# A change to a kernel

A Trainium2 kernel in raw Bass. Each change is traced through the code before it is run; then its result is given, and at the end why.

## The kernel

This version passes the check below. Parts that the changes do not touch are left out, as marked.

~~~python
from contextlib import ExitStack
import concourse.bass as bass
import numpy as np
from concourse import mybir
ALU = mybir.AluOpType
ACT = mybir.ActivationFunctionType
AX = mybir.AxisListType
F32 = mybir.dt.float32
BF16 = mybir.dt.bfloat16
I32 = mybir.dt.int32
B, S, D = 16, 128, 128
H = 16
HD = D // H
# ... lines 14 to 17 left out
SLOT = 2 * HD
UH = H // 2
UC = UH * S
TOP = S // 8
KC = TOP - 1
NB = 128 // TOP
NT = B // NB
MB = 4
LEAD, LAG = 2, 2
EDGE = 3
LATE_LOADS = 7
# ... lines 29 to 33 left out
def bc(ap, axis, n):
    shape = list(ap.shape)
    shape.insert(axis, n)
    return ap.unsqueeze(axis).to_broadcast(shape)
def after(eng, sem, count):
    if isinstance(count, int) and count <= 0:
        return
    eng.wait_ge(sem, count)
def has(b, stages=1):
    return not isinstance(b, int) or 0 <= b < B * stages
def slots(eng, slot, stages=1):
# ... lines 45 to 91 left out
def setup_small_heads(nc, ps, sb, packs, X, dram):
    S_ps, PT_ps, O_ps, M_ps = ps
    with ExitStack() as ctx:
        def sem(what):
            return ctx.enter_context(nc.semaphore(f"setup_{what}"))
        loaded, loaded_c, filled = sem("loaded"), sem("loaded_constants"), sem("filled")
        prepared = sem("prepared")
        products_a, copied_a = sem("products_a"), sem("copied_a")
        rope_step = sem("rope_step")
        sin_done, table_ready, zeros_ready = sem("sin_done"), sem("table_ready"), sem("zeros_ready")
        bias_spread, bias_product = sem("bias_spread"), sem("bias_product")
        block = ctx.enter_context(nc.Block())
        EARLY, EARLY_CONSTANTS = 4, 3
        @block.sync
        def _(sp):
            sp.dma_start(packs["first"][:], dram["first"]).then_inc(loaded, 16)
            sp.dma_start(X[:], dram["x"].rearrange("b s d -> s b d")).then_inc(loaded, 16)
# ... lines 109 to 123 left out
        def _(pe):
            pe.wait_ge(loaded, 16 * EARLY)
            nc.tensor.matmul(M_ps[:, 0:D], sb["a_lT"][:], sb["a_k0"][:], start=True, stop=True)
            nc.tensor.matmul(M_ps[:, D:2 * D], sb["a_lT"][:], sb["a_v0"][:], start=True, stop=True)
            nc.tensor.matmul(M_ps[:, 2 * D:2 * D + 1], sb["a_k0"][:], sb["a_bl"][:], start=True, stop=True)
            nc.tensor.matmul(M_ps[:, 2 * D + 1:2 * D + 2], sb["a_v0"][:], sb["a_bl"][:], start=True, stop=True)\
                .then_inc(products_a, 1)
            pe.wait_ge(bias_spread, 1)
            nc.tensor.matmul(O_ps[:, 0:D], sb["spread"][:, 0:D], sb["a_o"][:], start=True, stop=True)\
                .then_inc(bias_product, 1)
        @block.vector
        def _(dve):
            nc.vector.memset(sb["ones"][:], 1.0).then_inc(filled, 1)
            nc.vector.memset(sb["mhalf"][:], -0.5).then_inc(filled, 1)
# ... lines 138 to 146 left out
            nc.vector.tensor_copy(sb["pos4"][:], sb["pos4_i"][:]).then_inc(filled, 1)
# ... lines 148 to 153 left out
            nc.vector.tensor_tensor(angle[:, S:S + 4 * MB].rearrange("p (m c) -> p m c", m=MB), bc(sb["pos4"][:], 2, 4),
                                    bc(sb["inv4"][:], 1, MB), ALU.mult).then_inc(table_ready, 1)
# ... lines 156 to 176 left out
            nc.vector.tensor_scalar(sb["rope"][:, 0:2, :], sb["trig"][:, :, 0:S], float(HD) ** -0.5, None, ALU.mult)\
                .then_inc(table_ready, 1)
            nc.vector.tensor_copy(sb["rope"][:, 2:4, :], sb["trig"][:, :, 0:S]).then_inc(table_ready, 1)
            for at, which, sign in ((0, 0, 1.0), (4, 0, 1.0), (8, 1, -1.0), (12, 1, 1.0)):
                nc.vector.tensor_scalar(sb["cs_table"][:, :, at:at + 4],
                                        sb["trig"][:, which, S:].rearrange("p (m c) -> p m c", m=MB), sign, None,
                                        ALU.mult).then_inc(table_ready, 1)
# ... lines 184 to 202 left out
            nc.vector.tensor_tensor(sb["a_kb"][:], M_ps[:, 2 * D:2 * D + 1], sb["a_bk"][:], ALU.add)\
                .then_inc(copied_a, 1)
            nc.vector.tensor_tensor(sb["a_vb"][:], M_ps[:, 2 * D + 1:2 * D + 2], sb["a_bv"][:], ALU.add)\
                .then_inc(copied_a, 1)
            dve.wait_ge(copied_a, 4)
            nc.vector.tensor_scalar(sb["spread"][:, 0:D], sb["ones"][:], sb["a_vb"][:], None, ALU.mult)\
                .then_inc(bias_spread, 1)
            dve.wait_ge(bias_product, 1)
            nc.vector.tensor_tensor(sb["a_bias"][:], O_ps[:, 0:D], sb["a_bo"][:], ALU.add).then_inc(prepared, 1)
            for name in ("a_qb", "e_qb"):
                nc.vector.tensor_scalar(sb[name + "s"][:], sb[name][:], float(HD) ** -0.5, None, ALU.mult)\
                    .then_inc(prepared, 1)
            dve.wait_ge(prepared, 19)
            dve.wait_ge(table_ready, 8)
TERMS = ((0, 0), (0, 1), (1, 0), (1, 1), (0, 2), (2, 0))
# ... lines 218 to 231 stand in the diff
        return stages[b // B]
    def roped(b):
        return "rope" in stage(b)
    def front(b):
        before = sum(B if "rope" in w else B // 2 for w in stages[:b // B])
# ... lines 237 to 239 left out
    def rope_fronts(b):
        return sum(B for w in stages[:b // B] if "rope" in w) + (b % B if roped(b) else 0)
    def copies(b):
        return COPIES * (b // 6 + 1)
    def tokens(b, n=1):
        return slice(b % 2 * S, (b % 2 + n) * S)
    def kv_source(b):
        w = stage(b)
        if "context" in w:
            at = b % B * S
# ... lines 250 to 253 left out
    with ExitStack() as ctx:
        def sem(what):
            return ctx.enter_context(nc.semaphore(f"{name}_{what}"))
        xt_done, xt_ready, qk_done, k_ready = sem("xt_done"), sem("xt_ready"), sem("qk_done"), sem("k_ready")
        rope_prod, rope_sum, keys_masked = sem("rope_prod"), sem("rope_sum"), sem("keys_masked")
        high_ready, rest_ready, middle_ready, low_ready = (
            sem("high_ready"), sem("rest_ready"), sem("middle_ready"), sem("low_ready"))
        rows_zeroed, stacked = sem("rows_zeroed"), [sem(f"stacked{r}") for r in range(3)]
        v_done, v_ready = sem("v_done"), sem("v_ready")
        s_done, max_ready, max_part, mt_done, mt_ready = (
            sem("s_done"), sem("max_ready"), sem("max_part"), sem("mt_done"), sem("mt_ready"))
# ... lines 265 to 267 left out
        xb_ready, y_ready, var_ready, ve_ready, nmean_ready, rstd_ready, x_new = (
            sem("xb_ready"), sem("y_ready"), sem("var_ready"), sem("ve_ready"), sem("nmean_ready"),
            sem("rstd_ready"), sem("x_new"))
# ... lines 271 to 280 stand in the diff
                for t in terms:
# ... lines 282 to 304 left out
        def _(pe):
# ... lines 306 to 356 left out
                    last = nc.tensor.transpose(xT_ps[:, k * S:(k + 1) * S], X[:, (b + k) % B, :], sb["ident"][:])
                last.then_inc(xt_done, 1)
            def queries_and_keys(b):
                w = stage(b)
                pe.wait_ge(xt_ready, b // 2 + 1)
                after(pe, k_ready, plain_fronts(b))
                after(pe, rope_prod, rope_fronts(b))
                if "context" in w and b % B == 0:
                    pe.wait_ge(w["loaded"], 16)
                if roped(b):
                    for m, which in enumerate(("q", "qr", "k", "kr")):
                        src = xT[:, b // 2 % 3, :] if which[0] == "q" else kv_source(b)
                        last = nc.tensor.matmul(QK_ps[:, m * S:(m + 1) * S], w[which][:], src[:, tokens(b)],
                                                start=True, stop=True)
                else:
                    for m, which in enumerate(("q", "k")):
                        src = xT[:, b // 2 % 3, :] if which[0] == "q" else kv_source(b)
# ... lines 374 to 381 left out
            def gates(z, t):
# ... lines 383 to 390 left out
                for k in range(3):
                    gate = bank[:, k * S:(k + 1) * S]
                    nc.tensor.matmul(gate, sb["r_w"][:, k * D:(k + 1) * D], sb["xr"][:], start=True, stop=False)
# ... lines 394 to 402 stand in the diff
                    if has(i):
# ... lines 404 to 411 left out
                        pe.wait_ge(mt_ready, i + 1)
# ... lines 413 to 424 stand in the diff
                        pe.wait_ge(xt_ready, min(t + 6, N - 2) // 2 + 1)
                        if steps:
# ... lines 427 to 430 left out
                    if has(t + 5) and not roped(t + 5) and not even:
                        if steps:
                            after(pe, gates_ready, zg)
                        queries_and_keys(t + 5)
                    if steps and has(zg):
                        gates(zg, t)
# ... lines 437 to 442 stand in the diff
                    if steps:
                        after(pe, gates_ready, zg)
# ... lines 445 to 452 left out
                if has(n):
                    nc.tensor.transpose(ONT_ps, sb["ON"][:], sb["ident"][:]).then_inc(ont_done, 1)
# ... lines 455 to 460 stand in the diff
        def _(act):
            def exps(b, u):
# ... lines 463 to 483 left out
            def gates_out(z):
                act.wait_ge(gates_done, z + 1)
                act.wait_ge(c_ready, z + 1)
                bank = gate_bank(z + 6)
# ... lines 488 to 493 stand in the diff
                if has(i):
                    exps(i, 0)
# ... lines 496 to 516 left out
                if has(t):
                    act.wait_ge(mt_done, t + 1)
                    nc.scalar.activation(sb["mT"][:, t % 2, :], mT_ps, ACT.Copy).then_inc(mt_ready, 1)
                if has(n):
                    act.wait_ge(ont_done, n + 1)
# ... lines 522 to 536 stand in the diff
                dve.wait_ge(s_done, 2 * b + g + 1)
                nc.vector.tensor_reduce(sb["mx16"][:, :, 4 * g:4 * g + 4], S_ps.rearrange("p j (e k) -> p j e k", k=S),
                                        op=ALU.max, axis=AX.X).then_inc(max_ready, 1)
# ... lines 540 to 552 left out
            def slot(t):
# ... lines 554 to 561 left out
                if has(n):
                    heads = OT_ps.rearrange("p (h c) -> p h c", h=H)
                    dve.wait_ge(ot_done, n + 1)
                    nc.vector.reciprocal(sb["rden"][:], heads[:, :, HD]).then_inc(rden_ready, 1)
                    dve.wait_ge(rden_ready, n + 1)
# ... lines 567 to 572 stand in the diff
                if has(y):
# ... lines 574 to 577 left out
                if steps and has(zg):
                    cell(zg)
                if has(t + 6) and roped(t + 6):
# ... lines 581 to 586 stand in the diff
                                               op0=ALU.add, op1=ALU.mult).then_inc(terms, 1)
# ... lines 588 to 596 left out
            for t in slots_of:
# ... lines 598 to 603 stand in the diff
                mv = mvs[b % 2]
# ... lines 605 to 610 left out
                nc.gpsimd.tensor_tensor(sb["rstd"][:], sb["ve"][:], sb["mhalf"][:], ALU.pow).then_inc(rstd_ready, 1)
                pool.wait_ge(rstd_ready, b + 1)
                pool.wait_ge(nmean_ready, b + 1)
                nc.gpsimd.tensor_scalar(X[:, b % B, :], Ys[b % 2][:], sb["nmean"][:], sb["rstd"][:], ALU.add, ALU.mult)\
                    .then_inc(x_new, 1)
            def slot(t):
# ... lines 617 to 622 stand in the diff
                        pool.wait_ge(x_new, n + 1 - B)
# ... lines 624 to 635 left out
                    nc.gpsimd.tensor_tensor(keys, keys, stage(b)["key_mask"][:, b % B:b % B + 2, :]
                                            .rearrange("p b k -> p (b k)"), ALU.mult).then_inc(keys_masked, 1)
# ... lines 638 to 646 left out
                if has(b) and t % 2:
                    pair = b // 2
                    pool.wait_ge(middle_ready, pair + 1)
                    nc.gpsimd.tensor_tensor(parts[:, pair % 2, 2:6:3, :], rest[:], parts[:, pair % 2, 1:5:3, :],
                                            ALU.subtract).then_inc(low_ready, 1)
# ... lines 652 to 657 stand in the diff
    for engine, names in engines.items():
        sem = ctx.enter_context(nc.semaphore(f"{prefix}_{engine}_events"))
# ... lines 660 to 662 left out
def routed_ffn(nc, ps_all, sb, X, late_loaded):
    SB, SLOTS = 2048, NT * 128
# ... lines 665 to 678 stand in the diff
                   "attended x1 squares2 square_sum2 mean_square2 x1n cubed0 cubed1 inner0 inner1 gated0 "
                   "gated1 slot_w x2 spread_x2_0 spread_x2_1")
        norm = {n: ctx.enter_context(nc.semaphore(f"ffn_{n}"))
# ... lines 682 to 696 stand in the diff
        rot = sb["rot"][:].rearrange("p t (h c) -> p t h c", c=HD)
# ... lines 698 to 768 stand in the diff
            for what, source in (("k", sb["roped"][:, :, D:2 * D]), ("v", qkv[:, :, 2 * D:3 * D])):
# ... lines 770 to 810 left out
                    nc.tensor.matmul(banks[4 + 2 * t + g], sb["selT"][:, t * 128:(t + 1) * 128],
                                     big[:, (2 * t + g) * 512:(2 * t + g + 1) * 512], start=True, stop=True)\
                        .then_inc(norm["scattered"], 1)
        @block.scalar
        def _(act):
            def out_of(event, bank, dst, ready):
                act.wait_ge(ev[event], nth[event])
                nc.scalar.activation(dst, bank, ACT.Copy).then_inc(ev[ready], 1)
            nc.scalar.activation(sb["d_qs"][:], sb["d_as"][:], ACT.Copy, scale=float(HW) ** -0.5)
            for c in range(PAIRS):
                nc.scalar.activation(sb["spread"][:, c * D:(c + 1) * D], sb["ones"][:], ACT.Identity,
# ... lines 822 to 844 stand in the diff
            out_of("x1n_t", banks[0][:, 0:SLOTS], sb["x1nT"][:], "x1n_sb")
# ... lines 846 to 852 left out
            for c in range(BY_VECTOR):
                act.wait_ge(norm["shift"], c + 1)
                for b in range(4 * c, 4 * c + 4):
                    nc.scalar.activation(X3[:, b, :], PT3[:, b, :], ACT.Identity, bias=sb["nshift"][:, b:b + 1],
# ... lines 857 to 878 stand in the diff
            nc.gpsimd.tensor_tensor(sb["e_bias"][:], sb["e_bias"][:], sb["e_bp"][:], ALU.add)
            nc.gpsimd.tensor_tensor(sb["d_qbs"][:], sb["d_qb"][:], sb["d_qs"][:], ALU.mult).then_inc(ev["later_biases"], 1)
# ... lines 881 to 888 left out
        def _(dve):
            def tt(out, a, b_, op, done):
# ... lines 891 to 931 stand in the diff
            dve.wait_ge(ev["tokens_ready"], nth["tokens_ready"])
            tt(sb["sq"][:], tokens[:], tokens[:], ALU.mult, "squares")
            dve.wait_ge(ev["squares"], nth["squares"])
            total(sb["ss"][:], sb["sq"][:], "square_sum")
# ... lines 936 to 941 stand in the diff
# ... lines 942 to 1052 left out
            spread = big[:, 0:SB].rearrange("p (t b d) -> p t b d", t=NT, b=NB)
            for t in range(NT):
# ... lines 1055 to 1061 stand in the diff
                                               scalar=-1.0, in1=sb["ln16"][:, FOURS[c]], op0=ALU.mult,
# ... lines 1063 to 1085 left out
def wide_head_attention(nc, ps, sb, X, xs, late_loaded):
    S_ps, PT_ps, O_ps, M_ps = ps
    bank_a, bank_b, bank_c = S_ps[:, 2, :], S_ps[:, 3, :], M_ps
    with ExitStack() as ctx:
        def sem(what):
            return ctx.enter_context(nc.semaphore(f"wide_{what}"))
# ... lines 1092 to 1102 left out
        x_new, pool_step = sem("x_new"), sem("pool_step")
# ... lines 1104 to 1203 left out
                    nc.tensor.transpose(bank_a[:, 0:S], xs[:, p, :], sb["ident"][:]).then_inc(xt_done, 1)
# ... lines 1205 to 1349 left out
                    nc.gpsimd.tensor_tensor(sb["XG"][:, 1 - p, :], one(X, r), sb["beta"][:], ALU.add)
# ... lines 1351 to 1434 left out
def decoder(nc, dram, out):
    with ExitStack() as ctx:
        def buf(name, shape, dt=F32):
            return ctx.enter_context(nc.sbuf_tensor(name, shape, dt))
        banks = ctx.enter_context(nc.psum_tensor("banks", [128, 8, 512], F32))
        ps = [banks[:, 0:4, :], banks[:, 4:6, :], banks[:, 6, :], banks[:, 7, :]]
        X = buf("X", [S, B, D])
        xs = buf("xs", [S, 2, D])
        sb, packs = {}, {}
# ... lines 1444 to 1455 left out
        for name, shape in dict(
# ... lines 1457 to 1459 left out
                kmask=[D, B, S], mhalf=[S, 1], eps=[S, 1], a_qbs=[D, 1], e_qbs=[D, 1],
                xT=[D, 2, S], ctx=[D, B * S],
                mx_left=[S, 2, UH], causal_t1=[S, S], nmean=[S, 1],
                big=[128, 2 * H * S + 128], Vx=[S, 3, 2, H * 2 * SLOT], P=[S, 2, UH, S], PT=[S, 2, UH, S],
                mx=[S, UH], mx16=[S, 2, UH], rden=[S, H], ON=[S, D], ONT=[D, S],
                XB=[S, 2, D], Y=[S, D], YN=[S, D], bn=[S, 6], mv=[S, 2], ve=[S, 1], rstd=[S, 1],
# ... lines 1466 to 1474 stand in the diff
                rot=[128, NT, 2 * D], att=[128, NT * H, KC], rmax=[128, NT * H], rsum32=[128, NT * H],
                vsum=[128, NT * D], attended=[128, NT * D], fT=[D, NT * 128], x1=[128, NT, D],
                x1nT=[D, NT * 128], slot_w=[128, NT, NB], bn16=[S, B, 6], mv16=[S, B, 2], ve16=[S, B],
                r_bf=[D, 1], r_bi=[D, 1], r_c0=[D, 1], c2=[D, S], xr=[D, S], fg=[D, S], ig=[D, S], gg=[D, S],
# ... lines 1479 to 1485 left out
        big = sb["big"][:]
# ... lines 1487 to 1495 left out
        late_loaded = ctx.enter_context(nc.semaphore("late_loaded"))
# ... lines 1497 to 1500 left out
        cross0 = dict(q=sb["b_q"], qr=sb["b_qr"], k=sb["b_k"], kr=sb["b_kr"], v=sb["b_v"], o=sb["b_o"],
                      bias=sb["b_bias"], context=sb["ctx"], loaded=context_loaded, causal=sb["causal"], causal_t=sb["causal_t"],
                      rope=sb["rope"][:].rearrange("p n s -> p (n s)"))
        cross1 = dict(q=sb["e_q"], k=sb["e_k"], v=sb["e_v"], o=sb["e_o"], qb=sb["e_qbs"], kb=sb["e_kb"],
                      qs=float(HD) ** -0.5, bias=sb["e_bias"], context=sb["ctx"], loaded=context_loaded, key_mask=sb["kmask"])
        half, last = width(LATE) // 2, width(LAST) // 2
        later_loads = [
# ... lines 1508 to 1511 left out
            (sb["kmask"][:].rearrange("p b k -> p (b k)").bitcast(I32),
             bc(dram["mask_BxS2_ik0"].rearrange("b k -> (b k)"), 0, D), late_loaded),
# ... lines 1514 to 1520 stand in the diff
        small_head_attention(nc, "layer1", banks, sb, X, [cross1], own)
        recurrence_output(nc, banks[:, 0, :], sb, X, own, out)
def constants():
    part = np.arange(128)
    ident = np.eye(128, dtype=np.float32)
# ... lines 1526 to 1532 left out
            "iota": np.tile(np.arange(TOP, dtype=np.float32), (S, 1)),
# ... lines 1534 to 1562 left out
        packed, at = np.zeros((128, width(entries)), np.float32), 0
# ... lines 1564 to 1584 left out
~~~

## The check

Each version is built for the chip and then run in the instruction-level simulator with its race detector on. The run must end, and the outputs must be finite and agree with the reference within bounds. A version can fail by a data race, a semaphore race, a deadlock, NaN or inf, wrong values, a read of memory that it has not written, or a refusal by the build. The simulator fills memory that was never written with NaN and refuses most reads of bytes that still belong to an earlier tile. The race detector takes semaphore waits and drains, with what follows from them, as order. Queue order serves between TensorE's matmuls and transposes, except in the row-tile case below; on another engine it does not order a compute instruction's write after an earlier compute instruction's read, whatever the distance. It also counts as data races, when nothing orders them, two engines on one PSUM bank and 32-partition quadrant, reads included; two matmuls from different row tiles of one tiling mode into one bank and quadrant; and two Pool instructions in which different Q7 cores both read or both write the same 16 partitions, the cores being counted from each operand's start partition. A wait on an engine's compute instruction covers its earlier compute instructions. Most reads of SBUF or PSUM bytes last written under another tensor's name are refused, padding included.

## Change 1, to the kernel above

~~~diff
--- before.py
+++ after.py
@@ -218,14 +218,15 @@
 TERMS_OF_PART = TERMS[0:1], TERMS[1:4], TERMS[4:6]
 COPIES = 16 * len(TERMS)
 SUBTRAHENDS = 3
-def small_head_attention(nc, name, banks, sb, X, stages, own_outputs=None, later_loads=None):
+def small_head_attention(nc, name, banks, sb, X, stages, own_outputs=None, later_loads=None, late_loaded=None):
     N = B * len(stages)
-    steps = own_outputs is not None
+    steps, routes = own_outputs is not None, late_loaded is not None
     S_ps, T_ps, O_ps = banks[:, 0:2, :], banks[:, 2:4, :], banks[:, 4, 0:2 * S]
     ONT_ps, xr_ps = banks[:, 4, 2 * S:3 * S], banks[:, 4, 3 * S:4 * S]
     xT_ps, V_ps = banks[:, 5, 0:2 * S], banks[:, 5, 2 * S:4 * S]
     QK_ps = banks[:, 6, :]
     OT_ps, mT_ps, Y_ps = banks[:, 7, 0:2 * S], banks[:, 7, 2 * S:2 * S + S // 2].bitcast(BF16), banks[:, 7, 3 * S:4 * S]
+    others_ps, chosen_ps = banks[:, 7, 2 * S:3 * S], xr_ps[:, 0:2 * TOP].rearrange("p (n c) -> p n c", n=2)
     xT, QK, parts, rest, Vx, terms_of = sb["xT2"], sb["QK"], sb["parts"], sb["rest"], sb["Vx"], sb["stacked"]
     probs, Ys, mvs = (sb["P"], sb["PT"]), (sb["Y"], sb["Y2"]), (sb["mv"], sb["mv2"])
     def stage(b):
@@ -271,10 +272,17 @@
         if steps:
             xr_done, xr_ready, gates_done, gates_ready, terms, c_ready = (
                 sem(n) for n in ("xr_done", "xr_ready", "gates_done", "gates_ready", "terms", "c_ready"))
+        if routes:
+            weighed, summed, weight_ready, others_done, compared, counts_ready, sel_ready, chosen_done, chosen_ready = (
+                sem(n) for n in ("weighed", "summed", "weight_ready", "others_done", "compared", "counts_ready",
+                                 "sel_ready", "chosen_done", "chosen_ready"))
+            scaled = sem("scaled")
         block = ctx.enter_context(nc.Block())
-        slots_of = range(-8, N + 6)
+        slots_of = range(-8, N + (8 if routes else 6))
         def has(b):
             return 0 <= b < N
+        def routed(b):
+            return routes and N - B <= b < N
         @block.sync
         def _(sp):
             def stack(b, terms):
@@ -394,9 +402,20 @@
                     nc.tensor.matmul(gate, sb["r_u"][:, k * D:(k + 1) * D], sb["c2"][:], start=False, stop=True)
                 nc.tensor.matmul(bank[:, 3 * S:4 * S], sb["xr"][:], sb["r_wo"][:], start=True, stop=True)\
                     .then_inc(gates_done, 1)
+            def others_spread(z):
+                pe.wait_ge(weight_ready, z + 1)
+                nc.tensor.transpose(others_ps, sb["wt"][:, z:z + 1].to_broadcast([S, S]), sb["ident"][:])\
+                    .then_inc(others_done, 1)
+            def chosen(z):
+                pe.wait_ge(sel_ready, z + 1)
+                nc.tensor.matmul(chosen_ps[:, 0, :], X[:, z, :], sb["sel"][:, z, :], start=True, stop=True)
+                nc.tensor.matmul(chosen_ps[:, 1, :], sb["amask"][:, min(z, MB - 1), :], sb["sel"][:, z, :],
+                                 start=True, stop=True).then_inc(chosen_done, 1)
             def slot(t):
                 i, o, n, y, zx, zg = t - 1, t - 2, t - 3, t - 4, t - 5, t - 6
                 even = t % 2 == 0
+                if t == N - B:
+                    after(pe, late_loaded, 16 * LATE_LOADS if routes else 0)
                 for g in range(2):
                     if has(t):
                         causal_mask(t, g, S_ps, "causal", max_ready)
@@ -413,12 +432,16 @@
                     if has(y):
                         pe.wait_ge(ont_ready, y + 1)
                         after(pe, y_ready, y)
+                    if routed(t - 7):
+                        pe.wait_ge(compared, 2 * (t - 7 - (N - B)) + 2)
                     if has(n):
                         pe.wait_ge(o_ready, n + 1)
                         for u in range(2):
                             last = nc.tensor.transpose(OT_ps[:, u * S:(u + 1) * S], sb["O"][:, u * S:(u + 1) * S],
                                                        sb["ident"][:])
                         last.then_inc(ot_done, 1)
+                    if routed(zg):
+                        others_spread(zg - (N - B))
                     if has(y):
                         nc.tensor.matmul(Y_ps, sb["ONT"][:], stage(y)["o"][:], start=True, stop=True).then_inc(out_done, 1)
                     if has(t + 2) and even:
@@ -437,6 +460,8 @@
                 if has(o):
                     if steps and has(zg):
                         pe.wait_ge(xr_ready, zg + 1)
+                    if routed(t - 8):
+                        pe.wait_ge(chosen_ready, t - 8 - (N - B) + 1)
                     values(o)
                 if has(t + 8) and even:
                     after(pe, v_ready, (t + 2) // 2 + 1)
@@ -455,6 +480,8 @@
                 if steps and has(zx):
                     pe.wait_ge(x_new, zx + 1)
                     nc.tensor.transpose(xr_ps, X[:, zx % B, :], sb["ident"][:]).then_inc(xr_done, 1)
+                if routed(t - 7):
+                    chosen(t - 7 - (N - B))
             for t in slots_of:
                 slot(t)
         @block.scalar
@@ -488,6 +515,29 @@
                 for k, (gate, bias, scale) in enumerate((("fg", "r_bf", 0.5), ("ig", "r_bi", 0.5), ("gg", "r_bc", 1.0))):
                     nc.scalar.activation(sb[gate][:], bank[:, k * S:(k + 1) * S], ACT.Tanh, bias=sb[bias][:], scale=scale)
                 nc.scalar.activation(own_outputs[:, z, :], bank[:, 3 * S:4 * S], ACT.Copy).then_inc(gates_ready, 1)
+            def chosen_out(z):
+                act.wait_ge(chosen_done, z + 1)
+                nc.scalar.activation(sb["xsu"][:, :, z * TOP:(z + 1) * TOP], chosen_ps, ACT.Copy)\
+                    .then_inc(chosen_ready, 1)
+            def later_weights(at):
+                if at == 0:
+                    act.wait_ge(late_loaded, 16 * LATE_LOADS)
+                    nc.scalar.activation(sb["c_qkv"][:, 0:D], sb["c_qkv"][:, 0:D], ACT.Copy, scale=float(HD) ** -0.5)\
+                        .then_inc(scaled, 1)
+                if at == 1:
+                    act.wait_ge(scaled, 1)
+                    nc.scalar.activation(sb["c_qkv"][:], sb["c_qkv"][:], ACT.Identity, scale=sb["c_ln1"][:])
+                if at == 2:
+                    nc.scalar.activation(sb["c_w1"][:], sb["c_w1"][:], ACT.Identity, scale=sb["c_ln2"][:])
+                if at == 3:
+                    nc.scalar.activation(sb["c_w2"][:], sb["c_w2"][:], ACT.Copy, scale=0.5)
+                if at == 4:
+                    nc.scalar.activation(sb["r_u"][:], sb["r_u"][:], ACT.Copy, scale=0.5)
+                if at == 5:
+                    nc.scalar.activation(sb["r_uo"][:], sb["r_uo"][:], ACT.Copy, scale=0.5)
+                    nc.scalar.activation(sb["r_bf"][:], sb["r_bf0"][:], ACT.Copy, scale=0.5)
+                    nc.scalar.activation(sb["r_bi"][:], sb["r_bi0"][:], ACT.Copy, scale=0.5)
+                    nc.scalar.activation(sb["r_c0"][:], sb["r_c00"][:], ACT.Copy, scale=2.0)
             def slot(t):
                 i, o, n, zx, zg = t - 1, t - 2, t - 3, t - 5, t - 6
                 even = t % 2 == 0
@@ -522,15 +572,23 @@
                     after(act, out_done, n)
                     if steps and has(zx):
                         act.wait_ge(xr_done, zx + 1)
+                    if routed(t - 7):
+                        act.wait_ge(chosen_done, t - 7 - (N - B) + 1)
                     nc.scalar.activation(sb["ONT"][:], ONT_ps, ACT.Copy).then_inc(ont_ready, 1)
                 if steps and has(zx):
                     act.wait_ge(xr_done, zx + 1)
                     nc.scalar.activation(sb["xr"][:], xr_ps, ACT.Copy).then_inc(xr_ready, 1)
+                if routed(t - 7):
+                    chosen_out(t - 7 - (N - B))
                 if has(t + 8) and even:
                     act.wait_ge(xt_done, (t + 8) // 2 + 1)
                     nc.scalar.activation(xT[:, (t + 8) // 2 % 3, :], xT_ps, ACT.Copy).then_inc(xt_ready, 1)
+                if routes:
+                    later_weights(t - (N - B + 4))
             for t in slots_of:
                 slot(t)
+            if routes:
+                act.wait_ge(chosen_ready, B)
         @block.vector
         def _(dve):
             def maxima(b, g):
@@ -567,6 +625,8 @@
                     after(dve, ont_done, n)
                     nc.vector.tensor_tensor(sb["ON"][:].rearrange("p (h c) -> p h c", h=H), heads[:, :, 0:HD],
                                             bc(sb["rden"][:], 2, HD), ALU.mult).then_inc(on_ready, 1)
+                if routed(zg):
+                    comparisons(zg - (N - B))
                 if has(t):
                     maxima(t, 1)
                     split_maxima(t)
@@ -581,6 +641,32 @@
                     dve.wait_ge(qk_done, front(t + 6) + 1)
                     after(dve, rope_sum, rope_fronts(t + 6))
                     nc.vector.tensor_tensor(sb["RP"][:], QK_ps, stage(t + 6)["rope"], ALU.mult).then_inc(rope_prod, 1)
+                if routed(zg):
+                    ranks(zg - (N - B))
+                if routed(t - 5):
+                    weights(t - 5 - (N - B))
+            def weights(z):
+                own = sb["wt"][:, z:z + 1]
+                dve.wait_ge(weighed, z + 1)
+                nc.vector.tensor_reduce(own, sb["fg"][:], op=ALU.add, axis=AX.X).then_inc(summed, 1)
+                dve.wait_ge(summed, z + 1)
+                nc.vector.tensor_scalar(own, own, sb["c_rb"][:], None, ALU.add).then_inc(weight_ready, 1)
+            def comparisons(z):
+                own = sb["wt"][:, z:z + 1]
+                dve.wait_ge(others_done, z + 1)
+                dve.wait_ge(weight_ready, z + 1)
+                after(dve, counts_ready, z)
+                nc.vector.tensor_tensor(sb["XG"][:, 0, :], others_ps, own.to_broadcast([S, S]), ALU.is_ge)\
+                    .then_inc(compared, 1)
+                nc.vector.scalar_tensor_tensor(out=sb["XG"][:, 1, :], in0=others_ps, scalar=own, in1=sb["upper"][:],
+                                               op0=ALU.is_equal, op1=ALU.mult).then_inc(compared, 1)
+            def ranks(z):
+                counts = sb["counts"][:, z, :]
+                dve.wait_ge(compared, 2 * z + 2)
+                nc.vector.tensor_reduce(counts, sb["XG"][:], op=ALU.add, axis=AX.X).then_inc(counts_ready, 1)
+                dve.wait_ge(counts_ready, z + 1)
+                nc.vector.tensor_scalar(sb["sel"][:, z, :], sb["iota"][:], counts[:, 1:2], counts[:, 0:1], ALU.add,
+                                        ALU.is_equal).then_inc(sel_ready, 1)
             def cell(z):
                 dve.wait_ge(gates_ready, z + 1)
                 nc.vector.scalar_tensor_tensor(out=sb["ca"][:], in0=sb["fg"][:], scalar=1.0, in1=sb["c2"][:],
@@ -598,6 +684,8 @@
                 slot(t)
             if steps:
                 dve.wait_ge(c_ready, B + 1)
+            if routes:
+                dve.wait_ge(sel_ready, B)
         @block.gpsimd
         def _(pool):
             def normalise(b):
@@ -617,6 +705,11 @@
                 n, v = t - 3, t - 5
                 if has(v):
                     normalise(v)
+                if routed(v):
+                    z = v - (N - B)
+                    pool.wait_ge(x_new, v + 1)
+                    after(pool, summed, z)
+                    nc.gpsimd.tensor_tensor(sb["fg"][:], X[:, z, :], sb["c_rw_row"][:], ALU.mult).then_inc(weighed, 1)
                 if has(n):
                     after(pool, y_ready, n - 1)
                     if n >= B:
@@ -652,6 +745,8 @@
             for t in slots_of:
                 slot(t)
             pool.wait_ge(x_new, N)
+            if routes:
+                pool.wait_ge(weighed, B)
 GELU_C = float(np.sqrt(2 / np.pi))
 def counted(nc, ctx, prefix, **engines):
     sems, counts = {}, {}
@@ -665,14 +760,13 @@
     with ExitStack() as ctx:
         ev, nth = counted(
             nc, ctx, "ffn",
-            tensor="spread_t0 spread_t1 spread_t2 spread_t3 biases gathered tables tokens_t masks_u selected_t qkv "
-                   "dense_mask k0 k1 k2 k3 v0 v1 v2 v3 attended_t "
+            tensor="tokens_t qkv tables selected_t "
+                   "dense_mask biases k0 k1 k2 k3 v0 v1 v2 v3 attended_t "
                    "projected x1n_t hidden0 hidden1 ff",
-            scalar="biases_spread qkv_scaled weights_scaled biases_sb xsT u_ready selT_ready exps "
+            scalar="biases_spread selT_ready biases_sb exps "
                    "attended_sb x1n_sb hidden_sb0 hidden_sb1 tanhs0 tanhs1",
-            pool="weighed_late zeroed eq_masked key_mask rstd scaled_x later_biases rstd2",
-            vector="weighed_early summed_early summed_late weights spread0 spread1 spread2 spread3 eq0 eq1 eq2 eq3 ge count_ge "
-                   "count_eq rank factor select_padded select tokens_ready squares square_sum mean_square "
+            pool="rstd key_mask scaled_x later_biases rstd2",
+            vector="tokens_ready squares square_sum mean_square factor "
                    "cs_prod cs_ready wsel mask_prod mask_ready qkv_ready rot_sin rot_cos roped k0_prod "
                    "k0_sum k1_prod k1_sum k2_prod k2_sum k3_prod k3_sum masked row_max shifted row_sum row_inv "
                    "v0_prod v1_prod v2_prod v3_prod v_sum "
@@ -682,15 +776,13 @@
                 for n in ("scattered", "y", "stats", "var", "rstd", "shift", "x_new")}
         block = ctx.enter_context(nc.Block())
         banks = [ps_all[:, n, :] for n in range(8)]
-        scores4, upper4 = ps_all[:, 0:4, :], ps_all[:, 4:8, :]
         P, PT = (sb[n][:].rearrange("p u h k -> p (u h k)") for n in ("P", "PT"))
         big = sb["big"][:]
         wide = sb["QW"][:].rearrange("p u h k -> p (u h k)")
         hid, gate = wide[:, 0:NT * FF], wide[:, NT * FF:2 * NT * FF]
         repeat = wide.rearrange("p (j c) -> p j c", j=TOP)
         P3, PT3 = (t.rearrange("p (b d) -> p b d", b=B) for t in (P, PT))
-        wt, sel, rank = sb["wt"], sb["sel"], sb["rank"]
-        sel_flat = sel[:].rearrange("p b r -> p (b r)")
+        sel_flat = sb["sel"][:].rearrange("p b r -> p (b r)")
         qkv = sb["qkv"]
         qk = qkv[:, :, 0:2 * D].rearrange("p t (h c) -> p t h c", c=HD)
         roped = sb["roped"][:].rearrange("p t (h c) -> p t h c", c=HD)
@@ -698,71 +790,43 @@
         keys = big[:, 0:TOP * SLOTS].rearrange("p (j c) -> p j c", c=SLOTS)
         att = sb["att"]
         X3 = X[:]
-        def padded(t, more=0):
-            return big[:, SB + t * NB * 128:SB + (t + 1) * NB * 128 + more]
         PARTS = [slice(j, min(j + 4, KC)) for j in range(0, KC, 4)]
         HALVES = slice(0, NT * FF // 2), slice(NT * FF // 2, NT * FF)
         FOURS = [slice(c, c + 4) for c in range(0, B, 4)]
-        EARLIER, LATER = slice(0, B // 2), slice(B // 2, B)
         BY_VECTOR = 2
         @block.tensor
         def _(pe):
-            for c in range(4):
-                pe.wait_ge(ev[f"spread{c}"], nth[f"spread{c}"])
-                for b in range(4 * c, 4 * c + 4):
-                    last = nc.tensor.transpose(banks[c][:, (b % 4) * S:(b % 4 + 1) * S],
-                                               big[:, b * S:(b + 1) * S], sb["ident"][:])
-                last.then_inc(ev[f"spread_t{c}"], 1)
-            pe.wait_ge(late_loaded, 16 * LATE_LOADS)
+            chosen, umask = sb["xsu"][:, 0, :], sb["xsu"][:, 1, :]
+            for t in range(NT):
+                last = nc.tensor.transpose(banks[7][:, t * 128:(t + 1) * 128], chosen[:, t * 128:(t + 1) * 128],
+                                           sb["ident"][:])
+            last.then_inc(ev["tokens_t"], 1)
+            for t in range(NT):
+                tile = chosen[:, t * 128:(t + 1) * 128]
+                nc.tensor.matmul(banks[1 + t][:, 0:3 * D], tile, sb["c_qkv"][:], start=True, stop=True)
+                last = nc.tensor.matmul(banks[3][:, t:t + 1], tile, sb["c_rw"][:], start=True, stop=True)
+            last.then_inc(ev["qkv"], 1)
+            for t in range(NT):
+                last = nc.tensor.matmul(banks[5][:, t * 64:(t + 1) * 64], sel_flat[:, t * 128:(t + 1) * 128],
+                                        sb["cs_table"][:].rearrange("p m c -> p (m c)"), start=True, stop=True)
+            last.then_inc(ev["tables"], 1)
+            for t in range(NT):
+                last = nc.tensor.matmul(banks[6][:, t * 128:(t + 1) * 128], umask[:, t * 128:(t + 1) * 128],
+                                        sel_flat[:, t * 128:(t + 1) * 128], start=True, stop=True)
+            last.then_inc(ev["dense_mask"], 1)
+            for t in range(NT):
+                last = nc.tensor.transpose(banks[0][:, t * 128:(t + 1) * 128], sel_flat[:, t * 128:(t + 1) * 128],
+                                           sb["ident"][:])
+            last.then_inc(ev["selected_t"], 1)
+            pe.wait_ge(ev["tokens_ready"], nth["tokens_ready"])
             pe.wait_ge(ev["biases_spread"], nth["biases_spread"])
             for c in range(PAIRS):
                 nc.tensor.matmul(banks[7][:, 0:D], sb["spread"][:, c * D:(c + 1) * D], sb["d_o"][:, c * D:(c + 1) * D],
                                  start=(c == 0), stop=(c == PAIRS - 1))
             nc.tensor.matmul(banks[7][:, D:2 * D], sb["fT"][:, 0:D], sb["e_o"][:], start=True, stop=True)\
                 .then_inc(ev["biases"], 1)
-            pe.wait_ge(ev["select"], nth["select"])
-            pe.wait_ge(ev["select_padded"], nth["select_padded"])
+            pe.wait_ge(ev["roped"], nth["roped"])
             pe.wait_ge(ev["biases_sb"], nth["biases_sb"])
-            for t in range(NT):
-                for e in range(NB):
-                    last = nc.tensor.matmul(banks[7][:, t * 128:(t + 1) * 128], padded(t)[:, e * 128:(e + 1) * 128],
-                                            X3[:, NB * t + e, :], start=(e == 0), stop=(e == NB - 1))
-            last.then_inc(ev["gathered"], 1)
-            pe.wait_ge(late_loaded, 16 * LATE_LOADS)
-            pe.wait_ge(ev["weights_scaled"], nth["weights_scaled"])
-            for t in range(NT):
-                last = nc.tensor.matmul(banks[5][:, t * 64:(t + 1) * 64], sel_flat[:, t * 128:(t + 1) * 128],
-                                        sb["cs_table"][:].rearrange("p m c -> p (m c)"), start=True, stop=True)
-            last.then_inc(ev["tables"], 1)
-            pe.wait_ge(ev["tokens_ready"], nth["tokens_ready"])
-            for t in range(NT):
-                last = nc.tensor.transpose(banks[6][:, t * 128:(t + 1) * 128], sb["tokens"][:, t, :], sb["ident"][:])
-            last.then_inc(ev["tokens_t"], 1)
-            for m in range(MB):
-                end = B if m == MB - 1 else m + 1
-                last = nc.tensor.matmul(banks[4][:, m * TOP:end * TOP], sb["amask"][:, m, :],
-                                        sel_flat[:, m * TOP:end * TOP], start=True, stop=True)
-            last.then_inc(ev["masks_u"], 1)
-            pe.wait_ge(ev["ge"], nth["ge"])
-            for t in range(NT):
-                last = nc.tensor.transpose(banks[0][:, t * 128:(t + 1) * 128], sel_flat[:, t * 128:(t + 1) * 128],
-                                           sb["ident"][:])
-            last.then_inc(ev["selected_t"], 1)
-            pe.wait_ge(ev["xsT"], nth["xsT"])
-            for t in range(NT):
-                tile = sb["xsT"][:, t * 128:(t + 1) * 128]
-                nc.tensor.matmul(banks[1 + t][:, 0:3 * D], tile, sb["c_qkv"][:], start=True, stop=True)
-                last = nc.tensor.matmul(banks[3][:, t:t + 1], tile, sb["c_rw"][:], start=True, stop=True)
-            last.then_inc(ev["qkv"], 1)
-            pe.wait_ge(ev["u_ready"], nth["u_ready"])
-            pe.wait_ge(ev["xsT"], nth["xsT"])
-            for t in range(NT):
-                last = nc.tensor.matmul(banks[6][:, t * 128:(t + 1) * 128], sb["umask"][:, t * 128:(t + 1) * 128],
-                                        sel_flat[:, t * 128:(t + 1) * 128], start=True, stop=True)
-            last.then_inc(ev["dense_mask"], 1)
-            pe.wait_ge(ev["roped"], nth["roped"])
-            pe.wait_ge(ev["selT_ready"], nth["selT_ready"])
-            pe.wait_ge(ev["tokens_ready"], nth["tokens_ready"])
             pe.wait_ge(ev["mask_prod"], nth["mask_prod"])
             pe.wait_ge(ev["wsel"], nth["wsel"])
             pe.wait_ge(ev["cs_prod"], nth["cs_prod"])
@@ -822,23 +886,10 @@
                                      scale=sb["d_vb"][:, c:c + 1])
             nc.scalar.activation(sb["fT"][:, 0:D], sb["ones"][:], ACT.Identity, scale=sb["e_bv"][:])\
                 .then_inc(ev["biases_spread"], 1)
-            act.wait_ge(late_loaded, 16 * LATE_LOADS)
-            nc.scalar.activation(sb["c_qkv"][:, 0:D], sb["c_qkv"][:, 0:D], ACT.Copy, scale=float(HD) ** -0.5)\
-                .then_inc(ev["qkv_scaled"], 1)
-            act.wait_ge(ev["qkv_scaled"], nth["qkv_scaled"])
-            nc.scalar.activation(sb["c_qkv"][:], sb["c_qkv"][:], ACT.Identity, scale=sb["c_ln1"][:])
-            nc.scalar.activation(sb["c_w1"][:], sb["c_w1"][:], ACT.Identity, scale=sb["c_ln2"][:])
-            nc.scalar.activation(sb["c_w2"][:], sb["c_w2"][:], ACT.Copy, scale=0.5)
-            for dst, src, scale in (("r_u", "r_u", 0.5), ("r_uo", "r_uo", 0.5), ("r_bf", "r_bf0", 0.5),
-                                    ("r_bi", "r_bi0", 0.5), ("r_c0", "r_c00", 2.0)):
-                last = nc.scalar.activation(sb[dst][:], sb[src][:], ACT.Copy, scale=scale)
-            last.then_inc(ev["weights_scaled"], 1)
+            out_of("selected_t", banks[0][:, 0:SLOTS], sb["selT"][:], "selT_ready")
             act.wait_ge(ev["biases"], nth["biases"])
             nc.scalar.activation(sb["d_bias"][:], banks[7][:, 0:D], ACT.Copy)
             nc.scalar.activation(sb["e_bias"][:], banks[7][:, D:2 * D], ACT.Copy).then_inc(ev["biases_sb"], 1)
-            out_of("tokens_t", banks[6][:, 0:SLOTS], sb["xsT"][:], "xsT")
-            out_of("masks_u", banks[4][:, 0:SLOTS], sb["umask"][:], "u_ready")
-            out_of("selected_t", banks[0][:, 0:SLOTS], sb["selT"][:], "selT_ready")
             act.wait_ge(ev["shifted"], nth["shifted"])
             nc.scalar.activation(att[:], att[:], ACT.Exp).then_inc(ev["exps"], 1)
             out_of("attended_t", banks[0][:, 0:SLOTS], sb["fT"][:], "attended_sb")
@@ -857,22 +908,12 @@
                                          scale=sb["ln16"][:, b:b + 1])
         @block.gpsimd
         def _(pool):
-            nc.gpsimd.tensor_tensor(P3[:, LATER, :], X3[:, LATER, :], bc(sb["c_rw_row"][:], 1, B // 2), ALU.mult)\
-                .then_inc(ev["weighed_late"], 1)
-            nc.gpsimd.memset(big[:, SB:2 * SB], 0.0).then_inc(ev["zeroed"], 1)
-            for c in range(4):
-                pool.wait_ge(ev[f"eq{c}"], nth[f"eq{c}"])
-                last = nc.gpsimd.tensor_tensor(PT3[:, FOURS[c], :], PT3[:, FOURS[c], :], bc(sb["upper"][:], 1, 4),
-                                               ALU.mult)
-            last.then_inc(ev["eq_masked"], 1)
-            pool.wait_ge(late_loaded, 16 * LATE_LOADS)
-            key_mask = sb["kmask"][:].rearrange("p b k -> p (b k)")
-            nc.gpsimd.tensor_copy(key_mask, key_mask.bitcast(I32)).then_inc(ev["key_mask"], 1)
             pool.wait_ge(ev["mean_square"], nth["mean_square"])
             nc.gpsimd.tensor_tensor(sb["rms"][:], sb["ss"][:], sb["mhalf"][:].to_broadcast([128, NT]), ALU.pow)\
                 .then_inc(ev["rstd"], 1)
+            key_mask = sb["kmask"][:].rearrange("p b k -> p (b k)")
+            nc.gpsimd.tensor_copy(key_mask, key_mask.bitcast(I32)).then_inc(ev["key_mask"], 1)
             pool.wait_ge(ev["factor"], nth["factor"])
-            pool.wait_ge(ev["count_ge"], nth["count_ge"])
             nc.gpsimd.tensor_tensor(P3, X3, bc(sb["factor"][:], 2, D), ALU.mult).then_inc(ev["scaled_x"], 1)
             pool.wait_ge(ev["biases_sb"], nth["biases_sb"])
             nc.gpsimd.tensor_tensor(sb["d_bias"][:], sb["d_bias"][:], sb["d_bo"][:], ALU.add)
@@ -891,41 +932,7 @@
                 nc.vector.tensor_tensor(out, a, b_, op).then_inc(ev[done], 1)
             def total(out, in_, done, op=ALU.add):
                 nc.vector.tensor_reduce(out, in_, op=op, axis=AX.X).then_inc(ev[done], 1)
-            tt(P3[:, EARLIER, :], X3[:, EARLIER, :], bc(sb["c_rw_row"][:], 1, B // 2), ALU.mult, "weighed_early")
-            dve.wait_ge(ev["weighed_early"], nth["weighed_early"])
-            total(wt[:, EARLIER], P3[:, EARLIER, :], "summed_early")
-            dve.wait_ge(ev["weighed_late"], nth["weighed_late"])
-            total(wt[:, LATER], P3[:, LATER, :], "summed_late")
-            dve.wait_ge(ev["summed_early"], nth["summed_early"])
-            dve.wait_ge(ev["summed_late"], nth["summed_late"])
-            nc.vector.tensor_scalar(wt[:], wt[:], sb["c_rb"][:], None, ALU.add).then_inc(ev["weights"], 1)
-            dve.wait_ge(ev["weights"], nth["weights"])
-            for c in range(4):
-                nc.vector.tensor_copy(big[:, 4 * c * S:4 * (c + 1) * S].rearrange("p (b t) -> p b t", b=4),
-                                      bc(wt[:, FOURS[c]], 2, S)).then_inc(ev[f"spread{c}"], 1)
-            others = scores4.rearrange("p a (b j) -> p (a b) j", j=S)
-            for c in range(4):
-                dve.wait_ge(ev[f"spread_t{c}"], nth[f"spread_t{c}"])
-                tt(PT3[:, FOURS[c], :], others[:, FOURS[c], :], bc(wt[:, FOURS[c]], 2, S), ALU.is_equal, f"eq{c}")
-            tt(P3, others, bc(wt[:], 2, S), ALU.is_ge, "ge")
-            dve.wait_ge(ev["ge"], nth["ge"])
-            total(sb["count_ge"][:], P3, "count_ge")
-            dve.wait_ge(ev["eq_masked"], nth["eq_masked"])
-            total(sb["count_eq"][:], PT3, "count_eq")
-            dve.wait_ge(ev["count_eq"], nth["count_eq"])
-            dve.wait_ge(ev["count_ge"], nth["count_ge"])
-            tt(rank[:], sb["count_ge"][:], sb["count_eq"][:], ALU.subtract, "rank")
-            nc.vector.tensor_scalar(sb["factor"][:], sb["count_ge"][:], KC + 0.5, 1.0, ALU.is_gt, ALU.add)\
-                .then_inc(ev["factor"], 1)
-            dve.wait_ge(ev["rank"], nth["rank"])
-            dve.wait_ge(ev["zeroed"], nth["zeroed"])
-            for t in range(NT):
-                own = slice(t * NB, (t + 1) * NB)
-                last = nc.vector.tensor_tensor(padded(t, 128).rearrange("p (b w) -> p b w", w=128 + TOP)[:, :, 0:TOP],
-                                               bc(rank[:, own], 2, TOP), bc(sb["iota"][:], 1, NB), ALU.is_equal)
-            last.then_inc(ev["select_padded"], 1)
-            tt(sel[:], bc(rank[:], 2, TOP), bc(sb["iota"][:], 1, B), ALU.is_equal, "select")
-            dve.wait_ge(ev["gathered"], nth["gathered"])
+            dve.wait_ge(ev["tokens_t"], nth["tokens_t"])
             tokens = sb["tokens"]
             nc.vector.tensor_copy(tokens[:].rearrange("p t d -> p (t d)"), banks[7][:, 0:SLOTS])\
                 .then_inc(ev["tokens_ready"], 1)
@@ -936,6 +943,8 @@
             dve.wait_ge(ev["square_sum"], nth["square_sum"])
             nc.vector.tensor_scalar(sb["ss"][:], sb["ss"][:], 1.0 / D, RMS_EPS, ALU.mult, ALU.add)\
                 .then_inc(ev["mean_square"], 1)
+            nc.vector.tensor_scalar(sb["factor"][:], sb["counts"][:, :, 0], KC + 0.5, 1.0, ALU.is_gt, ALU.add)\
+                .then_inc(ev["factor"], 1)
             dve.wait_ge(ev["tables"], nth["tables"])
             prod = sb["cs_prod"]
             for t in range(NT):
@@ -1055,7 +1064,6 @@
                 tt(spread[:, t, :, :], bc(x1[:, t, :], 1, NB), bc(sb["slot_w"][:, t, :], 2, D), ALU.mult,
                    f"spread_x2_{t}")
             dve.wait_ge(ev["scaled_x"], nth["scaled_x"])
-            dve.wait_ge(ev["count_eq"], nth["count_eq"])
             def shift(c):
                 dve.wait_ge(norm["rstd"], c + 1)
                 nc.vector.scalar_tensor_tensor(out=sb["nshift"][:, FOURS[c]], in0=sb["mv16"][:, FOURS[c], 0],
@@ -1466,9 +1474,8 @@
                 d_qs=[128, PAIRS], d_qbs=[128, PAIRS], d_bias=[S, D], QW=[128, 2, PAIRS, S],
                 KW=[128, 2, PAIRS, 2, S], VW=[S, 2, PAIRS * 3 * HW], OT=[128, 2, PAIRS // 2 * S],
                 rsum=[S, 2, UH], rinv=[S, 2, UH],
-                pos4=[S, MB], cs_table=[S, MB, 2 * HD], amask=[S, MB, S], wt=[S, B], rank=[S, B],
-                sel=[S, B, TOP], count_ge=[S, B], count_eq=[S, B], factor=[S, B], xsT=[D, NT * 128],
-                umask=[S, NT * 128], selT=[128, NT * 128],
+                pos4=[S, MB], cs_table=[S, MB, 2 * HD], amask=[S, MB, S], wt=[S, B],
+                sel=[S, B, TOP], counts=[S, B, 2], factor=[S, B], xsu=[D, 2, NT * 128], selT=[128, NT * 128],
                 cs_prod=[128, NT, MB, 2 * HD], cs=[128, NT, 2 * HD], tokens=[128, NT, D], sq=[128, NT, D],
                 ss=[128, NT], rms=[128, NT], ss2=[128, NT], rms2=[128, NT], wsel=[128, NT],
                 mprod=[128, NT, NB, TOP], msel=[128, NT, TOP], qkv=[128, NT, 3 * D], roped=[128, NT, 2 * D],
@@ -1514,7 +1521,7 @@
             (packs["last"][:, 0:last], dram["last"][:, 0:last], late_loaded),
             (packs["last"][:, last:], dram["last"][:, last:], late_loaded),
             (sb["amask"][:], dram["L0_ffn_attention_mask"][:, 0, 0:S, 0:S].rearrange("m t k -> t m k"), late_loaded)]
-        small_head_attention(nc, "layer0", banks, sb, X, [self0, cross0], later_loads=later_loads)
+        small_head_attention(nc, "layer0", banks, sb, X, [self0, cross0], later_loads=later_loads, late_loaded=late_loaded)
         routed_ffn(nc, banks, sb, X, late_loaded)
         wide_head_attention(nc, ps, sb, X, xs, late_loaded)
         own = sb["QW"][:].rearrange("p u h k -> p (u h) k")
~~~

### Trace

1. The diff, hunk by hunk.
 - Signature: new `late_loaded`; the body sets `routes`. Layer 0 has N = 32, B = 16, so `routed(b)` means 16 <= b < 32.
 - PSUM views: `others_ps` is bank 7, columns 256 to 383. `chosen_ps` is bank 4, columns 384 to 399.
 - Ten semaphores are added and slots now run from -8 to 39.
 - PE: `others_spread`, `chosen`, a late-load wait at t = 16, a `compared` wait, and a `chosen_ready` wait in front of `values(o)`.
 - ACT: `chosen_out`, a `chosen_done` wait before the ONT copy, and `later_weights`.
 - DVE: `weights`, `comparisons`, `ranks`, on `wt`, `XG`, `counts` and `sel`.
 - Pool: product of X and `c_rw_row` into `fg`.
 - `routed_ffn`: routing, gather and weight scaling removed; `xsu` replaces `xsT` and `umask`.
 - Allocations: `rank`, `count_ge`, `count_eq`, `xsT`, `umask` go; `counts` and `xsu` come. The call passes `late_loaded`.

2. Pool to DVE through `fg`. Pool in slot t uses v = t - 5, first at t = 21 with z = 0. It waits `x_new` >= v + 1 and `summed` >= z before overwriting `fg`. DVE waits `weighed` >= z + 1 before reducing. For z = 15, t = 36, `summed` >= 15 protects the previous read. `c_rw_row`, `c_rb`, `upper` and `iota` were all used before any late wait in the old FFN, so none of them newly depends on the late loads. This handshake closes both ways.

3. Column of `wt`. The reduce increments `summed`, DVE waits it, and the in-place add increments `weight_ready`. PE waits `weight_ready` >= z + 1 before the transpose. With in[s, c] = wt[s], the output has row c, column s equal to wt[s], which is the layout `is_ge` against `own` needs. Only one tensor operand of each comparison is in PSUM, which the Trainium skill's PSUM page permits. `XG` is rewritten only after `counts_ready` >= z, so the reduction has released it.

4. Does `others_ps` collide with `mT_ps`, columns 256 to 319 of the same bank? In slot t, PE has waited `mt_ready` >= i + 1 before the spread, covering ACT's previous mT read. DVE runs `comparisons` before `maxima(t, 1)` and `split_maxima(t)`, whose results the next mT transpose needs. At slots t >= 32 there is no mT transpose. Closed by the DVE order and by the wait on its later result.

5. Does the spread meet DVE's read of Y in bank 7? At t = 36, `has(y)` is false, so `y_ready` is not waited. The spread of z = 14 waits `weight_ready` >= 15. DVE produces that at the end of its slot 35, after the Y read of y = 31. Closed. The OT transposes of slot t + 1 are held by `compared`: at t = 23 the wait is 2, at t = 34 it is 2 * 11 + 2 = 24. The existing Y matmul follows the OT transposes in the same bank; the DVE wait that orders it stands in left-out lines 554 to 561, so this point cannot be judged further.

6. Bank 4, early trips. At t = 23, PE waits `sel_ready` >= 1 and runs `chosen(0)`, then `chosen_done` becomes 1. ACT waits `chosen_done` >= 1 before its ONT read and again in `chosen_out(0)`, and reads bank 4. At t = 24, o = 22 exists, so PE waits `chosen_ready` >= 1 before `values(22)`. `chosen(1)` follows later in that slot, behind the same wait. A middle trip, t = 30: `chosen_ready` >= 7 is waited before `values(28)` and `chosen(7)`. Good so far.

7. Bank 4, last trips. The protecting wait is nested:
 `if has(o):` / `if routed(t - 8):` / `pe.wait_ge(chosen_ready, t - 8 - (N - B) + 1)`.
 With N = 32, `has(o)` means t <= 33. Yet `chosen` runs under `if routed(t - 7):` through t = 38. For t = 34 to 38 no `chosen_ready` wait runs. What else could order the write after ACT's preceding read?
 - t = 34: `chosen(11)` and the ONT transpose of n = 31 follow ACT's `chosen_out(10)`. PE waits `o_ready` >= 32. Whether its increment comes after `chosen_out(10)` on ACT depends on left-out lines, so this trip stays undecided.
 - t = 35: n = 32 is absent, so no `o_ready` wait runs. y = 31 exists and PE waits `ont_ready` >= 32. That increment is ACT's ONT copy of slot 34, which stands before `chosen_out(11)` in the same ACT slot. A wait on it does not cover the later read.

8. Can `sel_ready` give the order through DVE? `chosen(12)` waits `sel_ready` >= 13. `ranks(12)` ran in DVE slot 34 after `comparisons(12)`, which waited `others_done` >= 13. PE issued that spread in slot 34 before `chosen(11)`. The chain therefore ends before the first event of interest. `weight_ready` comes from DVE and Pool through `x_new`; nothing in it waits on `chosen_ready`. That semaphore is new, so no left-out old line can wait on it, and the only other wait is ACT's own closing `act.wait_ge(chosen_ready, B)`.

9. Concrete conflict: ACT's `chosen_out(11)` reads bank 4, columns 384 to 399, after `chosen_done` = 12. PE's `chosen(12)` writes the same columns in all quadrants with no wait on that read. Slots 36, 37 and 38 repeat it with z = 13, 14, 15, where neither ONT nor Y exists. `chosen_done` orders ACT after PE, but nothing orders PE after ACT. The Trainium skill's PSUM page says two engines on one bank and quadrant at once raise an error; here even the bytes coincide.

10. Remaining places. PE's and ACT's late waits ask for 16 * 7 = 112. Where the sync queue issues those loads is left out. `min(z, MB - 1)` picks the same mask as the removed loop. `counts[:, :, 0]` counts `is_ge` as `count_ge` did. `sel` compares iota + count_eq with count_ge, equal to the old rank test. `xsu` at `z * TOP` keeps the old slot order. Removed buffers outweigh the added ones.

11. Weighing. Routing arithmetic and the bank 7 sharing hold as far as printed. The drain of the pipeline does not: once `has(o)` turns false, the reuse guard of `chosen_ps` vanishes while the writer continues. The absence of ordering exists on every schedule, so the race detector is expected to report PE's write against ACT's read of bank 4. No certain earlier fault was found.

Verdict before the run: it fails with a data race (chance of passing: 6 in 100).

### Result

The version failed with a data race.

~~~text
PsumBankConflict: PSUM bank conflict (core 0): PE WRITE(banks) and the earlier Activation READ(banks) both use PSUM bank 4, partitions 0-31, and nothing orders them: the earlier instruction is Activation instruction #264 and engine PE is only synchronized with Activation instructions through #263.
Prior Instruction I-4231 : ACT Activation wait:S[layer0_chosen_done]>=11 out=[dt.float32@xsu_set+160:[[512, 128], [256, 2], [1, 16]]] in=[dt.float32@banks_set+2432:[[4096, 128], [1, 32]], 0, 1, 0] func=ActivationFunctionType.Copy  update:S[layer0_chosen_ready]++1
Current Instruction I-3606 :  PE Matmult wait:S[layer0_on_ready]>=32 out=[dt.float32@banks_set+2304:[[4096, 128], [1, 128]]] in=[dt.float32@loaded_constants_set:[[438, 128], [1, 128]], dt.float32@ON_set:[[128, 128], [1, 128]]] start_tensor_calc=True stop_tensor_calc=True is_transpose=True tile_size=(128, 128) tile_position=(0, 0)  update:S[layer0_ont_done]++1
~~~

## Trying a fix

Step 7 found it: in its undecided trip, t = 34, the ONT transpose waiting `on_ready` >= 32 meets ACT #264, `chosen_out(10)`. PE needs the `chosen_ready` wait outside `has(o)`. A similar ordering slip: `tensor=` lists `selected_t` before `dense_mask`, while PE issues them reversed; likely counts follow list position.

~~~diff
--- before.py
+++ after.py
@@ -458,9 +458,9 @@
                     if steps and has(zg):
                         gates(zg, t)
+                if routed(t - 8):
+                    pe.wait_ge(chosen_ready, t - 8 - (N - B) + 1)
                 if has(o):
                     if steps and has(zg):
                         pe.wait_ge(xr_ready, zg + 1)
-                    if routed(t - 8):
-                        pe.wait_ge(chosen_ready, t - 8 - (N - B) + 1)
                     values(o)
                 if has(t + 8) and even:
@@ -761,6 +761,6 @@
         ev, nth = counted(
             nc, ctx, "ffn",
-            tensor="tokens_t qkv tables selected_t "
-                   "dense_mask biases k0 k1 k2 k3 v0 v1 v2 v3 attended_t "
+            tensor="tokens_t qkv tables dense_mask "
+                   "selected_t biases k0 k1 k2 k3 v0 v1 v2 v3 attended_t "
                    "projected x1n_t hidden0 hidden1 ff",
             scalar="biases_spread selT_ready biases_sb exps "
~~~

The wait now runs for t = 24 to 39 with counts 1 to 16, ahead of every bank 4 write of its slot, the transpose of n = 31 included. ACT posts count t - 23 in its slot t - 1 after work PE has already issued, so no cycle arises. The list swap makes ACT wait for the transpose it copies. The remaining risk is a fault in the shortened `routed_ffn`, which the first run never reached, with many lines left out. Chance of passing: 77 in 100.

The patched version stopped with an error in the simulator.

~~~text
RuntimeError: Attempt to wait on semaphore #108 rec_normed but uncleared and last updated by setup_sin_done
~~~

### A second try, on top of the first

The first fault is gone; one that it hid shows. `rec_normed` has number 108, still holding what `setup_sin_done` left there, so the numbers likely go round and the total has grown too large. The allocator and `rec_` lines are left out. Recounted, the change opens ten more semaphores in layer0: nine in the tuple plus `scaled`; `routed_ffn` keeps one per engine. The repair is to win back ten. DVE makes six increments per z in fixed order, so five names share one. `others_done` and `chosen_done` alternate on PE, and `scaled` precedes `chosen_ready` on ACT. `weighed` can use `keys_masked`, idle without a key mask; layer1 has no rope, so `rope_prod` and `rope_sum` serve `xr_done` and `xr_ready`; setup's `bias_product` follows `products_a` on PE. That is three more, three fewer.

~~~diff
--- before.py
+++ after.py
@@ -100,5 +100,5 @@
         rope_step = sem("rope_step")
         sin_done, table_ready, zeros_ready = sem("sin_done"), sem("table_ready"), sem("zeros_ready")
-        bias_spread, bias_product = sem("bias_spread"), sem("bias_product")
+        bias_spread, bias_product = sem("bias_spread"), products_a
         block = ctx.enter_context(nc.Block())
         EARLY, EARLY_CONSTANTS = 4, 3
@@ -208,5 +208,5 @@
             nc.vector.tensor_scalar(sb["spread"][:, 0:D], sb["ones"][:], sb["a_vb"][:], None, ALU.mult)\
                 .then_inc(bias_spread, 1)
-            dve.wait_ge(bias_product, 1)
+            dve.wait_ge(bias_product, 2)
             nc.vector.tensor_tensor(sb["a_bias"][:], O_ps[:, 0:D], sb["a_bo"][:], ALU.add).then_inc(prepared, 1)
             for name in ("a_qb", "e_qb"):
@@ -271,11 +271,12 @@
             sem("rstd_ready"), sem("x_new"))
         if steps:
-            xr_done, xr_ready, gates_done, gates_ready, terms, c_ready = (
-                sem(n) for n in ("xr_done", "xr_ready", "gates_done", "gates_ready", "terms", "c_ready"))
+            xr_done, xr_ready = rope_prod, rope_sum
+            gates_done, gates_ready, terms, c_ready = (
+                sem(n) for n in ("gates_done", "gates_ready", "terms", "c_ready"))
         if routes:
-            weighed, summed, weight_ready, others_done, compared, counts_ready, sel_ready, chosen_done, chosen_ready = (
-                sem(n) for n in ("weighed", "summed", "weight_ready", "others_done", "compared", "counts_ready",
-                                 "sel_ready", "chosen_done", "chosen_ready"))
-            scaled = sem("scaled")
+            weighed = keys_masked
+            summed = weight_ready = compared = counts_ready = sel_ready = sem("sel_ready")
+            others_done = chosen_done = sem("chosen_done")
+            scaled = chosen_ready = sem("chosen_ready")
         block = ctx.enter_context(nc.Block())
         slots_of = range(-8, N + (8 if routes else 6))
@@ -404,9 +405,9 @@
                     .then_inc(gates_done, 1)
             def others_spread(z):
-                pe.wait_ge(weight_ready, z + 1)
+                pe.wait_ge(weight_ready, 6 * z + 2)
                 nc.tensor.transpose(others_ps, sb["wt"][:, z:z + 1].to_broadcast([S, S]), sb["ident"][:])\
                     .then_inc(others_done, 1)
             def chosen(z):
-                pe.wait_ge(sel_ready, z + 1)
+                pe.wait_ge(sel_ready, 6 * z + 6)
                 nc.tensor.matmul(chosen_ps[:, 0, :], X[:, z, :], sb["sel"][:, z, :], start=True, stop=True)
                 nc.tensor.matmul(chosen_ps[:, 1, :], sb["amask"][:, min(z, MB - 1), :], sb["sel"][:, z, :],
@@ -434,5 +435,5 @@
                         after(pe, y_ready, y)
                     if routed(t - 7):
-                        pe.wait_ge(compared, 2 * (t - 7 - (N - B)) + 2)
+                        pe.wait_ge(compared, 6 * (t - 7 - (N - B)) + 4)
                     if has(n):
                         pe.wait_ge(o_ready, n + 1)
@@ -459,5 +460,5 @@
                         gates(zg, t)
                 if routed(t - 8):
-                    pe.wait_ge(chosen_ready, t - 8 - (N - B) + 1)
+                    pe.wait_ge(chosen_ready, t - 8 - (N - B) + 2)
                 if has(o):
                     if steps and has(zg):
@@ -517,5 +518,5 @@
                 nc.scalar.activation(own_outputs[:, z, :], bank[:, 3 * S:4 * S], ACT.Copy).then_inc(gates_ready, 1)
             def chosen_out(z):
-                act.wait_ge(chosen_done, z + 1)
+                act.wait_ge(chosen_done, min(2 * z + 3, 2 * B))
                 nc.scalar.activation(sb["xsu"][:, :, z * TOP:(z + 1) * TOP], chosen_ps, ACT.Copy)\
                     .then_inc(chosen_ready, 1)
@@ -574,5 +575,5 @@
                         act.wait_ge(xr_done, zx + 1)
                     if routed(t - 7):
-                        act.wait_ge(chosen_done, t - 7 - (N - B) + 1)
+                        act.wait_ge(chosen_done, min(2 * (t - 7 - (N - B)) + 3, 2 * B))
                     nc.scalar.activation(sb["ONT"][:], ONT_ps, ACT.Copy).then_inc(ont_ready, 1)
                 if steps and has(zx):
@@ -589,5 +590,5 @@
                 slot(t)
             if routes:
-                act.wait_ge(chosen_ready, B)
+                act.wait_ge(chosen_ready, B + 1)
         @block.vector
         def _(dve):
@@ -650,11 +651,10 @@
                 dve.wait_ge(weighed, z + 1)
                 nc.vector.tensor_reduce(own, sb["fg"][:], op=ALU.add, axis=AX.X).then_inc(summed, 1)
-                dve.wait_ge(summed, z + 1)
+                dve.wait_ge(summed, 6 * z + 1)
                 nc.vector.tensor_scalar(own, own, sb["c_rb"][:], None, ALU.add).then_inc(weight_ready, 1)
             def comparisons(z):
                 own = sb["wt"][:, z:z + 1]
-                dve.wait_ge(others_done, z + 1)
-                dve.wait_ge(weight_ready, z + 1)
-                after(dve, counts_ready, z)
+                dve.wait_ge(others_done, max(2 * z, 1))
+                dve.wait_ge(weight_ready, 6 * z + 2)
                 nc.vector.tensor_tensor(sb["XG"][:, 0, :], others_ps, own.to_broadcast([S, S]), ALU.is_ge)\
                     .then_inc(compared, 1)
@@ -663,7 +663,7 @@
             def ranks(z):
                 counts = sb["counts"][:, z, :]
-                dve.wait_ge(compared, 2 * z + 2)
+                dve.wait_ge(compared, 6 * z + 4)
                 nc.vector.tensor_reduce(counts, sb["XG"][:], op=ALU.add, axis=AX.X).then_inc(counts_ready, 1)
-                dve.wait_ge(counts_ready, z + 1)
+                dve.wait_ge(counts_ready, 6 * z + 5)
                 nc.vector.tensor_scalar(sb["sel"][:, z, :], sb["iota"][:], counts[:, 1:2], counts[:, 0:1], ALU.add,
                                         ALU.is_equal).then_inc(sel_ready, 1)
@@ -686,5 +686,5 @@
                 dve.wait_ge(c_ready, B + 1)
             if routes:
-                dve.wait_ge(sel_ready, B)
+                dve.wait_ge(sel_ready, 6 * B)
         @block.gpsimd
         def _(pool):
@@ -709,5 +709,5 @@
                     z = v - (N - B)
                     pool.wait_ge(x_new, v + 1)
-                    after(pool, summed, z)
+                    after(pool, summed, 6 * z - 5)
                     nc.gpsimd.tensor_tensor(sb["fg"][:], X[:, z, :], sb["c_rw_row"][:], ALU.mult).then_inc(weighed, 1)
                 if has(n):
~~~

The number of semaphores returns to that of the passing kernel. DVE counts 6z + 1 to 6z + 6; PE reaches 1, 2, then 3 for `chosen(0)`, and 32 at the end; ACT ends at 17. Every shared counter is raised by one engine only, so an uncounted increment follows the counted ones. The risks are a left-out use of an aliased name, a miscounted wait, and an allocator that behaves otherwise than inferred. Chance of passing: 80 in 100.

The patched version passed the check.

The last run confirms that the moved wait and ten semaphores won back pass together; it was not run on a chip. Every part of the change stays, so the patch cures. That numbers go round, and that `tensor=` counts by list position, were guesses at left-out lines; the swap is not proven. The price is names that share counters: `xr_done` and `xr_ready` now need a call without rope stages, and `weighed` one without a key mask. That layer0 is such a call rests on the left-out lines of `self0` and on the pass.

## Why change 1 failed

The first fault's rule comes from the message and the Trainium skill's PSUM page: two engines on one bank and quadrant need an order, even at disjoint columns. Before the change there was no `chosen_ps`, so ACT had no such read of bank 4 in layer0 for the ONT transpose to meet.

That page measures an error when such accesses overlap in time, and mostly wrong data for the colliding reader, so a run on the chip can go wrong (not run).

The second fault's rule comes from the second message: a wait is refused on a semaphore number whose value an earlier owner left uncleared. The ten further semaphores of layer0 set it off: the run passed once ten were won back, seven by sharing in layer0 and three in setup and layer1. How numbers are handed out is left out.

The trace in hindsight. Step 7 decided the first fault: the wait nested under `if has(o):` vanishes from t = 34. It left t = 34 undecided on left-out ACT lines. The result settles that: `o_ready` >= 32 did not cover `chosen_out(10)`, and this pair is reported ahead of the `chosen(12)` pair that the trace predicted.

Steps 1 and 9 are false in "columns 384 to 399": `2 * TOP` = 32, so the range is 384 to 415.

The later overwrites of step 9 were real in the code, though unreported; the patched version orders them. Step 5's open Y matmul point rested on left-out lines; the pass raises no complaint there.

Step 1 counted ten added semaphores, but the trace never asked whether the kernel had numbers left for them. Step 10 also passed over `tensor=` naming `selected_t` before `dense_mask`, against the order on PE; no run shows whether that matters.

To carry over. When a new pipeline stage runs some slots later than the old ones, check that no wait guarding its PSUM bank is nested under an older stage's range test that turns false while the bank is still being written. Test the first drain slot for every writer of that bank, disjoint columns included. Count added semaphores over the whole kernel too: a later part may receive a number whose old value is still in it.
